# A change to a kernel

A Trainium2 kernel in Tile for eight cores. Each change is traced through the code before it is run; then its result is given, and at the end why.

## The inputs

From the reference program:

~~~python
kernel_name = 'mk_seq_preln_d1_jaxref_r2_0fa339'
~~~

The reference program's inputs, by name, type and shape, before any split over the cores:

~~~text
L0_attn_x: bfloat16 [2, 4096, 512]
L0_attn_ln_gamma: bfloat16 [512]
L0_attn_ln_beta: bfloat16 [512]
L0_attn_W_in: bfloat16 [2048, 512]
L0_attn_conv_w: bfloat16 [1024, 1, 4]
L0_attn_conv_b: bfloat16 [1024]
L0_attn_A_log: bfloat16 [1024, 16]
L0_attn_D_param: bfloat16 [1024]
L0_attn_W_xproj: bfloat16 [33, 1024]
L0_attn_W_dt: bfloat16 [1024, 33]
L0_attn_b_dt: bfloat16 [1024]
L0_attn_W_out: bfloat16 [512, 1024]
L0_ffn_cond: bfloat16 [4, 2048, 256]
L0_ffn_mask: bfloat16 [4, 2048]
L0_ffn_W_shared: bfloat16 [512, 512]
L0_ffn_W_expert: bfloat16 [512, 512]
L0_ffn_W_gate: bfloat16 [512, 7]
L0_ffn_bias: bfloat16 [512]
~~~

## The kernel

This version passes the check below. Parts that the changes do not touch are left out, as marked.

~~~python
from concourse import mybir
import concourse.bass as bass
DT = mybir.dt
ALU = mybir.AluOpType
ACTF = mybir.ActivationFunctionType
AX = mybir.AxisListType
BF = DT.bfloat16
FP = DT.float32
T = 512
NCH = 8
NS = 16
EPS = 1e-5
LIMIT = 9.9
def input_shard_spec():
    return {}
def clamped_layer(tc, ins, out):
    import contextlib
    nc = tc.nc
    V, S, G, PE = nc.vector, nc.scalar, nc.gpsimd, nc.tensor
    x_in = ins["L0_attn_x"]
    xpd = nc.dram_tensor("clamp_xp", [128, 33], FP)
    with contextlib.ExitStack() as es:
        cp = es.enter_context(tc.tile_pool(name="c_const", bufs=1))
        wk = es.enter_context(tc.tile_pool(name="c_wk", bufs=1))
        pm = es.enter_context(tc.psum_pool(name="c_ps", bufs=3))
        def load(shape, src, name):
            t = cp.tile(shape, BF, name=name)
            nc.sync.dma_start(out=t[:], in_=src)
            return t
        def f32(t, shape, name):
            r = cp.tile(shape, FP, name=name)
            V.tensor_copy(out=r[:], in_=t[:])
            return r
        idf = cp.tile([128, 128], FP, name="c_idf")
        G.memset(idf[:], 1.0)
        G.affine_select(out=idf[:], in_=idf[:], pattern=[[-1, 128]], compare_op=ALU.is_equal,
                        fill=0.0, base=0, channel_multiplier=1)
        ident = cp.tile([128, 128], BF, name="c_ident")
        V.tensor_copy(out=ident[:], in_=idf[:])
        mhalf = cp.tile([128, 1], FP, name="c_mhalf")
# ... lines 41 to 50 left out
        A = cp.tile([128, 8, NS], FP, name="c_A")
        S.activation(A[:], al[:], ACTF.Exp)
        V.tensor_scalar(out=A[:], in0=A[:], scalar1=-1.0, scalar2=None, op0=ALU.mult)
        iA = cp.tile([128, 8, NS], FP, name="c_iA")
        V.tensor_scalar(out=iA[:], in0=A[:], scalar1=1e-8, scalar2=None, op0=ALU.add)
        V.reciprocal(out=iA[:], in_=iA[:])
        def transposed(nm, src, rows, cols, name):
# ... lines 58 to 60 left out
            nat = wk.tile([p, nr, cols], BF, name=f"{name}_n", tag="c_nat")
            nc.sync.dma_start(out=nat[:], in_=src.rearrange("(j p) k -> p j k", p=p))
            t = cp.tile([pk, nk, rows], BF, name=name)
            for k in range(nk):
                for j in range(nr):
                    tp = pm.tile([pk, p], BF, name="c_tp", tag="c_tp")
                    PE.transpose(out=tp[:], in_=nat[:, j, k * pk:(k + 1) * pk], identity=ident[0:p, 0:p])
                    V.tensor_copy(out=t[:, k, j * p:(j + 1) * p], in_=tp[:])
            return t
        wiT = transposed("in", ins["L0_attn_W_in"][:], 2048, 512, "c_wiT")
        woT = transposed("out", ins["L0_attn_W_out"][:], 512, 1024, "c_woT")
# ... lines 72 to 75 left out
        h = cp.tile([128, 8, NS], FP, name="c_h")
        xpre = cp.tile([128, 8, 131], FP, name="c_xpre")
        def rows_of(ps_shape, lhs, rhs, n, name):
            ps = pm.tile(ps_shape, FP, name=name, tag="c_mm")
            for k in range(n):
                PE.matmul(ps[:], lhsT=lhs(k), rhs=rhs(k), start=(k == 0), stop=(k == n - 1))
            return ps
        def norm(src, dst, sc, off):
            bst = wk.tile([128, 6], FP, name="c_bst")
            V.bn_stats(out=bst[:], in_=src[:])
            mv = wk.tile([128, 2], FP, name="c_mv")
            V.bn_aggr(out=mv[:], in_=bst[:])
            rs = wk.tile([128, 1], FP, name="c_rs")
            V.tensor_scalar(out=rs[:], in0=mv[:, 1:2], scalar1=sc, scalar2=off, op0=ALU.mult, op1=ALU.add)
            G.tensor_tensor(out=rs[:], in0=rs[:], in1=mhalf[:], op=ALU.pow)
            V.tensor_scalar(out=dst[:], in0=src[:], scalar1=mv[:, 0:1], scalar2=rs[:, 0:1], op0=ALU.subtract, op1=ALU.mult)
        def tile_of_tokens(bb, t0):
            xt = wk.tile([128, 512], BF, name="c_xt")
            nc.sync.dma_start(out=xt[:], in_=x_in[bb, bass.ds(t0, 128), :])
            xn = wk.tile([128, 512], BF, name="c_xn")
            norm(xt, xn, 1.0 + EPS, EPS * EPS)
            xnT = wk.tile([128, 4, 128], BF, name="c_xnT")
            for k in range(4):
                tp = pm.tile([128, 128], BF, name="c_tp", tag="c_tp")
# ... lines 100 to 102 left out
            zs = wk.tile([128, 8, 128], FP, name="c_zs")
            for m in range(16):
                ps = rows_of([128, 128], lambda k: wiT[:, k, m * 128:(m + 1) * 128], lambda k: xnT[:, k, :], 4, "c_pi")
                if m < 8:
                    V.tensor_copy(out=xpre[:, m, 3:131], in_=ps[:])
                else:
                    S.activation(zs[:, m - 8, :], ps[:], ACTF.Silu)
            acc = wk.tile([128, 8, 128], FP, name="c_acc")
# ... lines 111 to 116 left out
            xs = wk.tile([128, 8, 128], BF, name="c_xs")
            S.activation(xs[:], acc[:], ACTF.Silu)
            ps = rows_of([128, 33], lambda k: xs[:, k, :], lambda k: wxT[:, k, :], 8, "c_px")
            xp = wk.tile([128, 33], FP, name="c_xp")
            V.tensor_copy(out=xp[:], in_=ps[:])
            nc.sync.dma_start(out=xpd[:], in_=xp[:])
            bc = wk.tile([128, 128, 33], FP, name="c_bc")
# ... lines 124 to 126 left out
            xpb = wk.tile([33, 128], BF, name="c_xpb")
            V.tensor_copy(out=xpb[:], in_=ps[:])
            dtt = wk.tile([128, 8, 128], FP, name="c_dt")
# ... lines 130 to 133 left out
            y = wk.tile([128, 8, 128], FP, name="c_y")
            W = 16
            for t1 in range(0, 128, W):
                ts = slice(t1, t1 + W)
                a = wk.tile([128, W, 8, NS], FP, name="c_a", bufs=2)
                v = wk.tile([128, W, 8, NS], FP, name="c_v", bufs=2)
                def over(t):
                    return t.unsqueeze(2).to_broadcast([128, W, NS])
                def state(t):
                    return t.unsqueeze(1).to_broadcast([128, W, NS])
                for m in range(8):
                    V.tensor_tensor(out=a[:, :, m, :], in0=over(dtt[:, m, ts]), in1=state(A[:, m, :]), op=ALU.mult)
# ... lines 146 to 151 left out
                for t in range(W):
                    V.tensor_tensor(out=a[:, t], in0=a[:, t], in1=h[:] if t == 0 else v[:, t - 1], op=ALU.mult)
                    V.tensor_tensor(out=v[:, t], in0=v[:, t], in1=a[:, t], op=ALU.add)
                    V.tensor_scalar(out=v[:, t], in0=v[:, t], scalar1=10.0, scalar2=-10.0, op0=ALU.min, op1=ALU.max)
                V.tensor_copy(out=h[:], in_=v[:, W - 1])
                for m in range(8):
                    V.tensor_tensor(out=a[:, :, m, :], in0=v[:, :, m, :], in1=bc[:, ts, 1 + NS:33], op=ALU.mult)
                    V.tensor_reduce(out=y[:, m, ts], in_=a[:, :, m, :], axis=AX.X, op=ALU.add)
            yz = wk.tile([128, 8, 128], BF, name="c_yz")
# ... lines 161 to 165 left out
            x2 = wk.tile([128, 512], FP, name="c_x2")
            V.tensor_tensor(out=x2[:], in0=ps[:], in1=xt[:], op=ALU.add)
            xf = wk.tile([128, 512], BF, name="c_xf")
            norm(x2, xf, 1.0, EPS)
            xfT = wk.tile([128, 4, 128], BF, name="c_xfT")
            for k in range(4):
                tp = pm.tile([128, 128], BF, name="c_tp", tag="c_tp")
# ... lines 173 to 175 left out
            lg = wk.tile([128, 8], FP, name="c_lg")
            V.memset(lg[:], -3.0e38)
            V.tensor_copy(out=lg[:, 0:7], in_=ps[:])
            m8 = wk.tile([128, 8], FP, name="c_m8")
            V.max(out=m8[:], in_=lg[:])
            nm = wk.tile([128, 1], FP, name="c_nm")
            V.tensor_scalar(out=nm[:], in0=m8[:, 0:1], scalar1=-1.0, scalar2=None, op0=ALU.mult)
            e2 = wk.tile([128, 2], FP, name="c_e2")
            S.activation(e2[:], m8[:, 0:2], ACTF.Exp, bias=nm[:])
            den = wk.tile([128, 1], FP, name="c_den")
# ... lines 186 to 188 left out
            ws = wk.tile([128, 1], FP, name="c_ws")
# ... lines 190 to 194 left out
            ot = wk.tile([128, 512], BF, name="c_ot")
# ... lines 196 to 202 left out
def kernel(tc, ins, outs):
    nc = tc.nc
    V, S, G, PE = nc.vector, nc.scalar, nc.gpsimd, nc.tensor
# ... lines 206 to 210 left out
    xgd = [nc.dram_tensor(f"xgd{c}", [8, 128, 512], BF) for c in range(NCH)]
    cd = [nc.dram_tensor(f"cd{c}", [NS, T], BF) for c in range(NCH)]
    og = [nc.dram_tensor(f"og{c}", [8, 128, 512], BF) for c in range(NCH)]
    import contextlib
    fp = tc.tile_pool(name="flag", bufs=1)
    es0 = contextlib.ExitStack()
    flag = es0.enter_context(fp).tile([1, 1], DT.int32, name="flag")
    with contextlib.ExitStack() as es:
        cp = es.enter_context(tc.tile_pool(name="const", bufs=1))
        pers = es.enter_context(tc.tile_pool(name="pers", bufs=1))
        wk = es.enter_context(tc.tile_pool(name="wk", bufs=2))
        sm = es.enter_context(tc.tile_pool(name="sm", bufs=4))
        ap_ = es.enter_context(tc.tile_pool(name="ap", bufs=10))
        gp = es.enter_context(tc.tile_pool(name="gp", bufs=3))
        psw = es.enter_context(tc.psum_pool(name="psw", bufs=3))
        psy = es.enter_context(tc.psum_pool(name="psy", bufs=2))
        psm = es.enter_context(tc.psum_pool(name="psm", bufs=3))
        rvd = [nc.dram_tensor(f"rvd{c}", [128, 8, 256], BF) for c in range(NCH - 1)]
        flags = pers.tile([1, 8, 1], FP, name="flags")
        rlast = pers.tile([128, 8, 256], BF, name="rlast")
        recv = rvd + [rlast]
        xpd = [nc.dram_tensor(f"xpd{c}", [8, 32, T], BF) for c in range(NCH)]
        xpe = [nc.dram_tensor(f"xpe{c}", [8, 1, T], BF) for c in range(NCH)]
        es.enter_context(tc.manual_schedule(engines={mybir.EngineType.PE, mybir.EngineType.Activation,
                                                     mybir.EngineType.DVE, mybir.EngineType.Pool, mybir.EngineType.SP}))
        x0 = [wk.tile([128, 512], BF, name="x0", tag="xt", bufs=4) for j in range(4)]
        win = wk.tile([128, 4, 512], BF, name="win", tag="wnat", bufs=1)
# ... lines 238 to 242 left out
        def load(shape, src, name, eng=None, dt=BF):
            t = cp.tile(shape, dt, name=name)
            (eng or nc.sync).dma_start(out=t[:], in_=src)
            return t
        def own(nm):
            return ins[nm][bass.ds(q * 256, 256)]
        al = load([128, 2, NS], own("L0_attn_A_log").rearrange("(m p) n -> p m n", p=128), "al", nc.scalar)
        xown = [None] * 3
        for c in (1, 2):
            xown[c] = cp.tile([128, 512], BF, name=f"xown{c}")
# ... lines 253 to 257 left out
        wxp = cp.tile([33, 256], BF, name="wxp")
# ... lines 259 to 267 left out
        idf = cp.tile([128, 128], FP, name="idf")
        ident = cp.tile([128, 128], BF, name="ident")
# ... lines 270 to 272 left out
        mhalf = cp.tile([128, 4], FP, name="mhalf")
        V.memset(mhalf[:], -0.5)
        lgs = cp.tile([128, 8], FP, name="lgs")
        V.memset(lgs[:], -3.0e38)
        mone = cp.tile([128, 1], FP, name="mone")
        V.memset(mone[:], -1.0)
        ones1 = cp.tile([1, 128], BF, name="ones1")
        V.memset(ones1[:], 1.0)
        dmat = cp.tile([128, 65], BF, name="dmat")
        V.memset(dmat[:], 0.0)
        V.tensor_copy(out=ident[:], in_=idf[:])
# ... lines 284 to 287 left out
        hm = cp.tile([128, 2], FP, name="hm")
        V.tensor_reduce(out=hm[:], in_=idf[:].rearrange("p (h r) -> p h r", h=2), axis=AX.X, op=ALU.add)
        drep = cp.tile([128, 65, NS], BF, name="drep")
        def ln_tiles(xts, res):
            n = len(xts)
            mv = sm.tile([128, 4, 2], FP, name="mv")
            for i, xt in enumerate(xts):
                bst = sm.tile([128, 6], FP, name="bst")
                V.bn_stats(out=bst[:], in_=xt[:])
                V.bn_aggr(out=mv[:, i, :], in_=bst[:])
            vv = sm.tile([128, 4], FP, name="vv")
            V.tensor_scalar(out=vv[:, 0:n], in0=mv[:, 0:n, 1], scalar1=1.0 + EPS, scalar2=EPS * EPS,
                            op0=ALU.mult, op1=ALU.add)
            rs = sm.tile([128, 4], FP, name="rs")
            G.tensor_tensor(out=rs[:, 0:n], in0=vv[:, 0:n], in1=mhalf[:, 0:n], op=ALU.pow)
            yield
            for i, xt in enumerate(xts):
                xn = wk.tile([128, 512], BF, name="xn")
                V.tensor_scalar(out=xn[:], in0=xt[:], scalar1=mv[:, i, 0:1], scalar2=rs[:, i:i + 1],
                                op0=ALU.subtract, op1=ALU.mult)
                tp = psm.tile([128, 4, 128], BF, name="tp", tag="mm")
# ... lines 309 to 312 left out
        def f32(src, shape, name):
            t = cp.tile(shape, FP, name=name)
            V.tensor_copy(out=t[:], in_=src)
            return t
        A = cp.tile([128, 2, NS], FP, name="A")
        iA = cp.tile([128, 2, NS], FP, name="iA")
        Am = cp.tile([128, 2, NS], FP, name="Am")
        xm = pers.tile([128, NCH, 4], FP, name="xm")
        bTs = pers.tile([128, 4 * NCH, NS], BF, name="bTs")
        iAb = cp.tile([128, 2, NS], BF, name="iAb")
        iAr = cp.tile([128, 2, NS], FP, name="iAr")
        wt = cp.tile([128, 4, 4, 128], BF, name="wt")
        biasx = cp.tile([128, 4], FP, name="biasx")
        cdg = cp.tile([128, 2, 4, 128], BF, name="cdg")
        idg = cp.tile([128, 2, NS, 128], BF, name="idg")
        wxT = cp.tile([128, 2, 33], BF, name="wxT")
        sel = cp.tile([128, 32], BF, name="sel")
        selF = cp.tile([128, 32], FP, name="selF")
        wdBC = cp.tile([128, 2, 128], BF, name="wdBC")
        wd0 = cp.tile([4, 2, 128], BF, name="wd0")
        iAT = cp.tile([NS, 2, 128], BF, name="iAT")
        def prep_in():
            bps = psy.tile([128, 4], FP, name="bps", tag="yp0", bufs=1)
            for k in range(4):
                tp = psm.tile([128, 4, 128], BF, name="tp", tag="mm")
                for m in range(4):
                    PE.transpose(out=tp[:, m, :], in_=win[:, m, k * 128:(k + 1) * 128], identity=ident[:])
                wraw = wk.tile([128, 4, 128], BF, name="wraw", tag="ot", bufs=2)
# ... lines 341 to 347 left out
        def prep_conv():
            for m in range(2):
                for k in range(4):
                    V.tensor_scalar(out=cdg[:, m, k, :], in0=ident[:], scalar1=cwf[:, m, k:k + 1], scalar2=None, op0=ALU.mult)
            tp = psm.tile([128, 2, 34], BF, name="tpx", tag="mm")
            for m in range(2):
                PE.transpose(out=tp[:, m, 0:33], in_=wxp[:, m * 128:(m + 1) * 128], identity=ident[0:33, 0:33])
            V.tensor_copy(out=wxT[:], in_=tp[:, :, 0:33])
        def prep_A():
            S.activation(A[:], al[:], ACTF.Exp)
            V.tensor_scalar(out=A[:], in0=A[:], scalar1=-1.0, scalar2=None, op0=ALU.mult)
            V.tensor_scalar(out=iA[:], in0=A[:], scalar1=1e-8, scalar2=None, op0=ALU.add)
            V.reciprocal(out=iA[:], in_=iA[:])
            V.tensor_scalar(out=Am[:], in0=A[:], scalar1=0.001, scalar2=None, op0=ALU.mult)
            V.tensor_copy(out=iAb[:], in_=iA[:])
            V.tensor_copy(out=iAr[:], in_=iAb[:])
        def prep_x():
            V.tensor_reduce(out=selF[:], in_=idf[:].rearrange("p (r n) -> p n r", n=32), axis=AX.X, op=ALU.add)
            V.tensor_copy(out=sel[:], in_=selF[:])
            rp = wk.tile([128, 2, 132], BF, name="rep", bufs=1)
# ... lines 368 to 371 left out
            for wid, src, dst in ((128, lambda m: rp[:, m, 0:128], wdBC), (4, lambda m: rp[:, m, 128:132], wd0),
                                  (NS, lambda m: iAb[:, m, :], iAT)):
                tp = psm.tile([wid, 2, 128], BF, name="tpw", tag="mm")
# ... lines 375 to 377 left out
        woT = cp.tile([128, 2, 512], BF, name="woT")
        wsT = cp.tile([128, 4, 512], BF, name="wsT")
        weT = cp.tile([128, 4, 512], BF, name="weT")
        carry = [cp.tile([128, NS], BF, name=f"carry{m}") for m in range(2)]
        def late_weights():
            for m in range(2):
                for n in range(NS):
                    G.tensor_scalar(out=idg[:, m, n, :], in0=ident[:], scalar1=iAr[:, m, n:n + 1], scalar2=None, op0=ALU.mult)
        def ffn_weights():
            yield 28
            for m in range(2):
                tp = psm.tile([128, 4, 128], BF, name="tp", tag="mm")
# ... lines 390 to 393 left out
            for i, (nm, dst) in enumerate((("L0_ffn_W_shared", wsT), ("L0_ffn_W_expert", weT))):
                src = wk.tile([128, 4, 512], BF, name="wffn", tag="wnat", bufs=1)
                nc.sync.dma_start(out=src[:], in_=ins[nm][:].rearrange("(j p) k -> p j k", p=128))
                yield 32 + i * 9
                for k in range(4):
                    tp = psm.tile([128, 4, 128], BF, name="tp", tag="mm")
# ... lines 400 to 409 left out
        def fe0(c):
# ... lines 411 to 413 left out
            else:
                xt = wk.tile([128, 512], BF, name="xt", tag="xt", bufs=4)
                nc.sync.dma_start(out=xt[:], in_=x_in[bass.ds(b, 1), bass.ds(q * 128 + c * T, 128), :].rearrange("o p f -> (o p) f"))
            yield 4
            mv = sm.tile([128, 2], FP, name="mv1")
            bst = sm.tile([128, 6], FP, name="bst")
            V.bn_stats(out=bst[:], in_=xt[:])
            yield 5
            V.bn_aggr(out=mv[:], in_=bst[:])
            yield 6
            vv = sm.tile([128, 1], FP, name="vv1")
            V.tensor_scalar(out=vv[:], in0=mv[:, 1:2], scalar1=1.0 + EPS, scalar2=EPS * EPS, op0=ALU.mult, op1=ALU.add)
            rs = sm.tile([128, 1], FP, name="rs1")
            G.tensor_tensor(out=rs[:], in0=vv[:], in1=mhalf[:, 0:1], op=ALU.pow)
            yield 12
            xn = wk.tile([128, 512], BF, name="xn")
            V.tensor_scalar(out=xn[:], in0=xt[:], scalar1=mv[:, 0:1], scalar2=rs[:, 0:1], op0=ALU.subtract, op1=ALU.mult)
            yield 13
            tp = psm.tile([128, 4, 128], BF, name="tp", tag="mm")
# ... lines 433 to 435 left out
            snd = wk.tile([128, 512], BF, name="xsnd", bufs=1)
# ... lines 437 to 440 left out
            xnT = wk.tile([128, 4, 4, 128], BF, name="xnT", bufs=2)
# ... lines 442 to 444 left out
        def in_proj_x(c, f=None):
# ... lines 446 to 448 left out
            xpre = wk.tile([128, 2, T + 3], BF, name="xpre", bufs=2)
            d["xpre"] = xpre
            if c == 0:
                V.memset(xpre[:, :, 0:3], 0.0)
            else:
                S.copy(xpre[:, :, 0:3], st[c - 1]["xpre"][:, :, T:T + 3])
            for m in range(2):
                ps = psm.tile([128, T], FP, name="ps_in", tag="mm")
# ... lines 457 to 461 left out
                if f is not None and m == 0:
                    next(f)
                S.activation(xpre[:, m, 3:T + 3], ps[:], ACTF.Identity, bias=biasx[:, m:m + 1])
        def pre_x(c, fn=ACTF.Identity):
            d = st[c]
            yield 7
            xs = wk.tile([128, 2, T], BF, name="xs", bufs=3)
            d["xs"] = xs
            for m in range(2):
                ps = psm.tile([128, T], FP, name="ps_cv", tag="mm")
# ... lines 472 to 477 left out
        def pre_z(c, fn=ACTF.Identity):
            d = st[c]
            yield 15
            zs = wk.tile([128, 2, T], BF, name="zs", bufs=4)
            d["zs"] = zs
            for m in range(2):
                ps = psm.tile([128, T], FP, name="ps_z", tag="mm")
# ... lines 485 to 490 left out
        def pre_dt(c, fn=ACTF.Identity):
            d = st[c]
            yield 19
            dtt = wk.tile([128, 2, T], FP, name="dtt")
            d["dt"] = dtt
            g, gD = d["g"]
            for m in range(2):
                ps = psm.tile([128, T], FP, name="ps_dt", tag="mm")
                PE.matmul(ps[:], lhsT=wdBC[:, m, :], rhs=g[:], start=True, stop=False)
                PE.matmul(ps[:], lhsT=wd0[:, m, :], rhs=gD[:], start=False, stop=True)
                yield 20 + m
                S.activation(dtt[:, m, :], ps[:], fn, bias=bdtf[:, m:m + 1])
        def act_group(cx, cz, cd_):
# ... lines 504 to 511 left out
            yield 21
            xp = xproj(cx) if cx is not None else None
            if xp is not None:
                next(xp)
                next(xp)
                next(xp)
            if cd_ is not None:
                dtt = st[cd_]["dt"]
# ... lines 520 to 525 left out
        def silu_x(c):
            yield 5
            xs = st[c]["xs"]
            S.activation(xs[:], xs[:], ACTF.Silu)
        def xproj(c):
# ... lines 531 to 533 left out
            ps = psm.tile([33, T], FP, name="ps_xp", tag="mm")
# ... lines 535 to 537 left out
            xpb = wk.tile([33, T], BF, name="xpb", bufs=1)
# ... lines 539 to 544 left out
            g = wk.tile([128, T], BF, name="g")
            gd = wk.tile([4, T], BF, name="gd")
# ... lines 547 to 549 left out
        def x_tr(c):
# ... lines 551 to 553 left out
            tp = psm.tile([128, 4, 2, 128], BF, name="tp_xT", tag="mm")
# ... lines 555 to 558 left out
            xT = wk.tile([128, 2, 4, 2, 128], BF, name="xT", bufs=3)
            S.activation(xT[:, 0], tp[:], ACTF.Copy, scale=hm[:, 0:1])
            if c == 0:
                V.tensor_scalar(out=xT[:, 1], in0=tp[:], scalar1=hm[:, 1:2], scalar2=None, op0=ALU.mult)
            else:
                S.activation(xT[:, 1], tp[:], ACTF.Copy, scale=hm[:, 1:2])
            d["xT"] = xT
        def token_max(c):
            for i in range(4):
                yield 20 + i
                mj = wk.tile([128, 2, 2, 128], BF, name="mj", tag="jk", bufs=1)
                V.tensor_scalar(out=mj[:], in0=st[c]["xT"][:, :, i], scalar1=0.2785, scalar2=None, op0=ALU.max, op1=ALU.max,
                                accum_out=xm[:, c, i:i + 1])
        def fe2(c):
# ... lines 573 to 575 left out
            psc = psm.tile([NS, T], FP, name="ps_c", tag="mm")
            PE.matmul(psc[:], lhsT=sel[:, 16:32], rhs=g[:], start=True, stop=True)
            psb = psm.tile([128, 4, NS], FP, name="ps_bt", tag="mm")
# ... lines 579 to 582 left out
            crow = wk.tile([NS, T], BF, name="crow", bufs=1)
# ... lines 584 to 589 left out
            bl = wk.tile([128, NS], BF, name="bl", bufs=3)
            V.tensor_tensor(out=bl[:], in0=drep[:, 64, :], in1=bT[:, 3, :], op=ALU.mult)
            d["bl"] = bl
            bd = wk.tile([128, 4, 65, NS], BF, name="bd")
# ... lines 594 to 597 left out
        def fe3(c):
# ... lines 599 to 601 left out
            psb2 = psm.tile([NS, T], FP, name="ps_b", tag="mm")
# ... lines 603 to 605 left out
            cbp = wk.tile([NS, T], BF, name="cbp", bufs=1)
            V.tensor_tensor(out=cbp[:], in0=psb2[:], in1=crow[:], op=ALU.mult)
            xg = wk.tile([128, 2, T], BF, name="xg", bufs=3)
            d["xg"] = xg
            yield 23
            for m in range(2):
                ps = psm.tile([128, T], FP, name="ps_g", tag="mm")
# ... lines 613 to 616 left out
        def load_cbc(c, ng):
            t = wk.tile([128, 4, T], BF, name="cbc", bufs=3)
            nc.sync.dma_start(out=t[:].rearrange("p n t -> p (n t)"),
                              in_=cd[c][ng * 4:ng * 4 + 4, :].rearrange("n t -> (n t)").partition_broadcast(128))
            st[c].setdefault("cbc", {})[ng] = t
        SL = [(c, ng, m, k) for c in range(NCH) for ng in range(4) for m in range(2) for k in range(4)]
        NSL = len(SL)
        LA, LW, LAG = 9, 2, 9
        at, wps, gts, cgs = {}, {}, {}, {}
        def emit_a(s):
            c, ng, m, k = SL[s]
            n = ng * 4 + k
            a = ap_.tile([128, T], FP, name="a")
            S.activation(a[:], st[c]["dt"][:, m, :], ACTF.Exp, scale=A[:, m, n:n + 1], bias=Am[:, m, n:n + 1])
            at[s] = a
        def emit_w(s):
# ... lines 633 to 635 left out
            wp = psw.tile([128, T], FP, name="wp")
            for i in range(8):
                w = 65 if i < 7 else 64
                PE.matmul(wp[:, i * 64:i * 64 + w], lhsT=d["xT"][:, i % 2, i // 2, m, :], rhs=d["bd"][:, i // 2, 0:w, n],
                          start=(i == 0), stop=(i == 7 and c == 0), skip_group_check=True)
# ... lines 641 to 646 left out
        def emit_scan(s):
# ... lines 648 to 650 left out
            if k == 0:
                gts[g] = gp.tile([128, 4, T], BF, name="gt")
            gt = gts[g]
            V.tensor_tensor_scan(out=gt[:, k, :], data0=wps.pop(s)[:], data1=at.pop(s)[:],
                                 initial=0.0, op0=ALU.add, op1=ALU.mult)
            if k % 2:
                if k == 1:
                    cgs[g] = gp.tile([128, 4, T], BF, name="cg", bufs=3)
                ks = slice(k - 1, k + 1)
                if c < NCH - 1:
                    G.tensor_copy(out=carry[m][:, n - 1:n + 1], in_=gt[:, ks, T - 1])
                E = V if c == NCH - 1 and ng == 3 and m == 1 else G
                E.tensor_tensor(out=cgs[g][:, ks, :], in0=gt[:, ks, :], in1=st[c]["cbc"][ng][:, ks, :], op=ALU.mult)
        def emit_y(s):
            c, ng, m, k = SL[s]
            n = ng * 4 + k
            d = st[c]
            if n == 0:
                d[("yp", m)] = psy.tile([128, T], FP, name=f"yp{m}", bufs=1)
                if m == 0:
                    d["yz"] = wk.tile([128, 2, T], BF, name="yz")
            yp = d[("yp", m)]
            PE.matmul(yp[:], lhsT=idg[:, m, n, :], rhs=cgs[s // 4][:, k, :], start=(n == 0), stop=False)
            if n == NS - 1:
                PE.matmul(yp[:], lhsT=ident[:], rhs=d["xg"][:, m, :], start=False, stop=True)
                def fin():
                    V.tensor_tensor(out=d["yz"][:, m, :], in0=yp[:], in1=d["zs"][:, m, :], op=ALU.mult)
                later.append([2, fin])
        later = []
        def run_later(all_=False):
            for e in list(later):
                e[0] -= 1
                if e[0] < 0 or all_:
                    later.remove(e)
                    e[1]()
        def be(c):
            d = st[c]
            fast = c >= NCH - 2
            last = c == NCH - 1
            xr = wk.tile([128, 512], BF, name="xr", bufs=2)
            for h in range(2):
                nc.sync.dma_start(out=xr[h * 64:(h + 1) * 64, :], in_=x_in[h, bass.ds(pid * 64 + c * T, 64), :])
            yield 12
            snd = wk.tile([128, 8, 4, 64], BF, name="snd", tag="wnat", bufs=1)
            for j in range(4):
                ps = psm.tile([128, T], FP, name="ps_o", tag="mm")
                for m in range(2):
                    PE.matmul(ps[:], lhsT=woT[:, m, j * 128:(j + 1) * 128], rhs=d["yz"][:, m, :], start=(m == 0), stop=(m == 1))
                yield 13 + j
                (V.tensor_copy if last and j % 2 else S.copy)(snd[:, :, j, :], ps[:].rearrange("p (s t) -> p s t", s=8))
            n = cc.remote_dma_broadcast_einops(recv[c][:], snd[:].rearrange("p s j t -> p s (j t)"), remote_sem=sems[4 * c + 2],
                                               rearrange="R p S f -> S p R f")
            yield 25
            cc.wait_inc(sems[4 * c + 2], n, acquire=[recv[c][:]])
            if last:
                rt = rlast
            else:
                rt = wk.tile([128, 16, 2, 64], BF, name="rt", bufs=1)
                for h in range(2):
                    nc.sync.dma_start(out=rt[:, :, h, :], in_=recv[c][:, h * 4:h * 4 + 4, :].rearrange("p r (j t) -> p (r j) t", j=4))
            yield 29
            ps = psm.tile([128, 512], FP, name="ps_x2", tag="mm")
            PE.matmul(ps[:], lhsT=ident[:], rhs=xr[:], start=True, stop=False, skip_group_check=True)
            for r in range(4):
                for j in range(4):
                    if not last:
                        PE.matmul(ps[:, j * 128:(j + 1) * 128], lhsT=rt[:, r * 4 + j].rearrange("p h t -> p (h t)"), rhs=ident[:],
                                  start=False, stop=(r == 3 and j == 3), skip_group_check=True)
                        continue
                    for h in range(2):
                        PE.matmul(ps[h * 64:(h + 1) * 64, j * 128:(j + 1) * 128], lhsT=rt[:, h * 4 + r, j * 64:(j + 1) * 64], rhs=ident[:],
                                  start=False, stop=(h == 1 and r == 3 and j == 3), skip_group_check=True)
                yield 30 + r
            x2 = wk.tile([128, 512], FP, name="x2", bufs=1)
            SE = V if fast else G
            nmu = sm.tile([128, 1], FP, name="nmu")
            rs = sm.tile([128, 1], FP, name="rs2")
            vv = sm.tile([128, 1], FP, name="vv2")
            xf = wk.tile([128, 512], BF, name="xf", bufs=1)
            yield 34
            if fast:
                bst = sm.tile([128, 6], FP, name="bst")
                mv = sm.tile([128, 2], FP, name="mv1")
                S.copy(x2[:], ps[:])
                V.bn_stats(out=bst[:], in_=ps[:])
                V.bn_aggr(out=mv[:], in_=bst[:])
                V.tensor_scalar(out=vv[:], in0=mv[:, 1:2], scalar1=EPS, scalar2=None, op0=ALU.add)
                G.tensor_tensor(out=rs[:], in0=vv[:], in1=mhalf[:, 0:1], op=ALU.pow)
                V.tensor_scalar(out=xf[:], in0=x2[:], scalar1=mv[:, 0:1], scalar2=rs[:, 0:1], op0=ALU.subtract, op1=ALU.mult)
            else:
                s1 = sm.tile([128, 1], FP, name="s1")
                S.activation(x2[:], ps[:], ACTF.Identity, accum_out=s1[:])
                yield 35
                G.tensor_scalar(out=nmu[:], in0=s1[:], scalar1=-1.0 / 512, scalar2=None, op0=ALU.mult)
                yield 37
                jk = wk.tile([128, 512], BF, name="jk", bufs=1)
                s2 = sm.tile([128, 1], FP, name="s2")
                S.activation(jk[:], x2[:], ACTF.Square, bias=nmu[:], accum_out=s2[:])
                yield 39
                G.tensor_scalar(out=vv[:], in0=s2[:], scalar1=1.0 / 512, scalar2=EPS, op0=ALU.mult, op1=ALU.add)
                G.tensor_tensor(out=rs[:], in0=vv[:], in1=mhalf[:, 0:1], op=ALU.pow)
                G.tensor_scalar(out=xf[:], in0=x2[:], scalar1=nmu[:, 0:1], scalar2=rs[:, 0:1], op0=ALU.add, op1=ALU.mult)
            yield 34 if fast else 42
            tp = psm.tile([128, 4, 128], BF, name="tp", tag="mm")
            for k in range(4):
                PE.transpose(out=tp[:, k, :], in_=xf[:, k * 128:(k + 1) * 128], identity=ident[:])
            yield 34 if fast else 44
            xfT = wk.tile([128, 4, 128], BF, name="xfT", bufs=1)
            S.copy(xfT[:], tp[:])
            yield 35 if fast else 45
            pg = psm.tile([128, 7], FP, name="ps_gate", tag="mm")
            for k in range(4):
                PE.matmul(pg[:], lhsT=xfT[:, k, :], rhs=wg[:, k, :], start=(k == 0), stop=(k == 3))
            yield 36 if fast else 46
            lg = lgs
            S.copy(lg[:, 0:7], pg[:])
            def shared():
                p1 = psm.tile([128, 512], FP, name="ps_sh", tag="mm")
                for k in range(4):
                    PE.matmul(p1[:], lhsT=xfT[:, k, :], rhs=wsT[:, k, :], start=(k == 0), stop=False)
                    if k == 1:
                        yield 37 if fast else 55
                PE.matmul(p1[:], lhsT=ones1[:], rhs=fb[:], start=False, stop=True)
                d["p1"] = p1
            if fast:
                yield from shared()
            else:
                yield 48
            m8 = sm.tile([128, 8], FP, name="m8")
            V.max(out=m8[:], in_=lg[:])
            nm = sm.tile([128, 1], FP, name="nm")
            SE.tensor_scalar(out=nm[:], in0=m8[:, 0:1], scalar1=-1.0, scalar2=None, op0=ALU.mult)
            yield 38 if fast else 50
            e2 = sm.tile([128, 2], FP, name="e2")
            S.activation(e2[:], m8[:, 0:2], ACTF.Exp, bias=nm[:])
            if not fast:
                yield 54
                yield from shared()
                yield 56
            sh = wk.tile([128, 512], FP, name="sh", bufs=1)
            S.copy(sh[:], d["p1"][:])
            yield 38 if fast else 57
            p2 = psm.tile([128, 512], FP, name="ps_ex", tag="mm")
            for k in range(4):
                PE.matmul(p2[:], lhsT=xfT[:, k, :], rhs=weT[:, k, :], start=(k == 0), stop=(k == 3))
                if k == 1:
                    yield 39 if fast else 58
            yield 40 if fast else 59
            den = sm.tile([128, 1], FP, name="den")
            SE.tensor_tensor(out=den[:], in0=e2[:, 0:1], in1=e2[:, 1:2], op=ALU.add)
            if fast:
                V.reciprocal(out=den[:], in_=den[:])
            else:
                G.tensor_tensor(out=den[:], in0=den[:], in1=mone[:], op=ALU.pow)
            ew = sm.tile([128, 2], FP, name="ew")
            SE.tensor_scalar(out=ew[:], in0=e2[:], scalar1=den[:, 0:1], scalar2=None, op0=ALU.mult)
            wsum = sm.tile([128, 1], FP, name="wsum")
            SE.tensor_tensor(out=wsum[:], in0=ew[:, 0:1], in1=ew[:, 1:2], op=ALU.add)
            SE.tensor_tensor(out=sh[:], in0=sh[:], in1=x2[:], op=ALU.add)
            yield 41 if fast else 64
            ot = wk.tile([128, 512], BF, name="ot")
            V.scalar_tensor_tensor(out=ot[:], in0=p2[:], scalar=wsum[:, 0:1], in1=sh[:], op0=ALU.mult, op1=ALU.add)
            n = cc.remote_dma_broadcast_einops(og[c][:], ot[:], remote_sem=sems[4 * c + 3], repeat="R p f -> S R p f")
            yield 47 if fast else 69
            cc.wait_inc(sems[4 * c + 3], n, acquire=[og[c][:]])
            for h in range(2):
                nc.sync.dma_start(out=out[h, c * T:(c + 1) * T, :].rearrange("(r p) f -> r p f", r=8),
                                  in_=og[c][:, h * 64:(h + 1) * 64, :])
        def run(g):
            for _ in g:
                pass
        xnT0 = wk.tile([128, 4, 4, 128], BF, name="xnT", bufs=2)
        ln0 = ln_tiles(x0, [xnT0[:, j].rearrange("p a b -> p (a b)") for j in range(4)])
        st[0]["xnT"] = xnT0
        f1 = fe0(1)
        f2 = fe0(2)
        next(ln0)
        prep_A()
        gamf = f32(gam[:], [128, 4], "gamf")
        for k in range(4):
            next(f1)
        cwf = f32(cw[:], [128, 2, 4], "cwf")
        cbf = f32(cb[:], [128, 2], "cbf")
        pi = prep_in()
        for k in range(4):
            next(pi)
            next(ln0)
        run(pi)
        run(ln0)
        next(f1)
        next(f1)
        run(in_proj_x(0, f1))
        prep_conv()
        run(pre_x(0, ACTF.Silu))
        bdtf = f32(bdt[:], [128, 2], "bdtf")
        dpf = f32(dp[:], [128, 2], "dpf")
        for k in range(4):
            next(f2)
        prep_x()
        V.tensor_copy(out=drep[:], in_=dmat[:].unsqueeze(2).to_broadcast([128, 65, NS]))
        xp0 = xproj(0)
        for k in range(3):
            next(xp0)
        late_weights()
        run(f1)
        run(pre_z(0, ACTF.Silu))
        next(f2)
        next(f2)
        run(x_tr(0))
        run(xp0)
        fe20 = fe2(0)
        for k in range(3):
            next(fe20)
        next(f2)
        next(fe20)
        dt0 = pre_dt(0, ACTF.Softplus)
        for k in range(3):
            next(dt0)
        run(fe20)
        run(dt0)
        st[0]["dtok"] = True
        ip1 = in_proj_x(1)
        for k in range(5):
            next(ip1)
        for ng in range(3):
            load_cbc(0, ng)
        run(f2)
        streams = []
        def step(s):
            for e in list(streams):
                while e[0] <= s:
                    try:
                        e[0] = e[2] + next(e[1])
                    except StopIteration:
                        streams.remove(e)
                        break
        def start(g, base):
            streams.append([base + next(g), g, base])
        def bound():
            yield 2
            tp = psm.tile([NS, 2, 128], FP, name="ps_ia", tag="mm")
            for m in range(2):
                PE.transpose(out=tp[:, m, :], in_=iA[:, m, :], identity=idf[:])
            yield 3
            im = sm.tile([NS, 1], FP, name="im")
            V.tensor_reduce(out=im[:], in_=tp[:].rearrange("p a b -> p (a b)"), axis=AX.X, op=ALU.min)
            dg = sm.tile([NS, NS], FP, name="dg")
            V.tensor_scalar(out=dg[:], in0=idf[0:NS, 0:NS], scalar1=im[:, 0:1], scalar2=-1.0, op0=ALU.mult, op1=ALU.mult)
            o16 = sm.tile([NS, 128], FP, name="o16", bufs=1)
            V.memset(o16[:], 1.0)
            yield 4
            pr = psm.tile([128, NS], FP, name="ps_ir", tag="mm")
            PE.matmul(pr[:], lhsT=o16[:], rhs=dg[:], start=True, stop=True)
            yield 5
            ir = sm.tile([128, NS], FP, name="ir", bufs=1)
            V.tensor_copy(out=ir[:], in_=pr[:])
            bm = sm.tile([128, NCH, 4], FP, name="bm", bufs=1)
            ba = wk.tile([128, NCH * 4, NS], BF, name="ba", tag="jk", bufs=1)
            G.tensor_tensor(out=ba[:], in0=bTs[:], in1=ir[:].unsqueeze(1).to_broadcast([128, NCH * 4, NS]), op=ALU.mult)
            yield 10
            V.tensor_reduce(out=bm[:].rearrange("p a b -> p (a b)"), in_=ba[:], axis=AX.X, op=ALU.max, apply_absolute_value=True)
            V.tensor_tensor(out=bm[:], in0=bm[:], in1=xm[:], op=ALU.mult)
            mx = sm.tile([128, 1], FP, name="mx")
            V.tensor_reduce(out=mx[:], in_=bm[:].rearrange("p a b -> p (a b)"), axis=AX.X, op=ALU.max)
            yield 15
            tq = psm.tile([1, 128], FP, name="ps_mx", tag="mm")
            PE.transpose(out=tq[:], in_=mx[:], identity=idf[:])
            yield 16
            m1 = sm.tile([1, 1], FP, name="m1")
            V.tensor_reduce(out=m1[:], in_=tq[:], axis=AX.X, op=ALU.max)
            n = cc.remote_dma_broadcast_einops(flags[:], m1[:], remote_sem=sems[4 * NCH], repeat="R p f -> S p R f")
            yield 22
            cc.wait_inc(sems[4 * NCH], n, acquire=[flags[:]])
            V.tensor_reduce(out=m1[:], in_=flags[:].rearrange("p r f -> p (r f)"), axis=AX.X, op=ALU.max)
            V.tensor_scalar(out=flag[:], in0=m1[:], scalar1=LIMIT, scalar2=None, op0=ALU.is_gt)
        next_a = next_w = 0
        for c in range(NCH):
            B = c * 32
            o = [6] + [0] * 9
            if c == 0:
                streams.append([0, ip1, 0])
                start(fe3(0), -18)
                start(pre_x(1), -7)
                start(silu_x(1), 0)
                start(xproj(1), -14)
                start(pre_z(1), -3)
                start(token_max(0), 0)
                o = [16, 9, 2, 1, 1, -1, 2, 3, 2, 6]
            if c + 1 < NCH:
                start(fe2(c + 1), B + o[0])
                start(x_tr(c + 1), B + o[1])
                start(token_max(c + 1), B + o[1])
            if c + 2 < NCH:
                start(in_proj_x(c + 2), B + o[2])
                start(pre_x(c + 2), B + o[3])
                start(pre_z(c + 2), B + o[4])
            if c + 1 < NCH:
                start(pre_dt(c + 1), B + o[5])
                zz = [cz for cz in ((1, 2) if c == 0 else (c + 2,)) if cz < NCH]
                start(act_group(c + 2 if c + 2 < NCH else None, zz, c + 1), B + o[6])
                start(fe3(c + 1), B + o[7])
            if c + 3 < NCH:
                start(fe0(c + 3), B + o[9])
            if c == 0:
                start(ffn_weights(), B)
            if c > 0:
                start(be(c - 1), B)
            if c == NCH - 1:
                start(bound(), B)
                be_last = be(NCH - 1)
                next(be_last)
            for j in range(32):
                s = B + j
                while next_w < NSL and next_w <= s + LW and (next_w // 32 == c or j >= 32 - LW):
                    emit_w(next_w)
                    next_w += 1
                while next_a < NSL and next_a <= s + min(LA, 2 + s // 2) and "dtok" in st[SL[next_a][0]] and not hold[0]:
                    emit_a(next_a)
                    next_a += 1
                step(s)
                emit_scan(s)
                run_later()
                if j % 8 == 6 and s > 8:
                    nxt = c * 4 + j // 8 + 2
                    if nxt < NCH * 4:
                        load_cbc(nxt // 4, nxt % 4)
                if s >= LAG:
                    emit_y(s - LAG)
        for s in range(NSL - LAG, NSL):
            emit_y(s)
            run_later(True)
            step(NSL + s - NSL + LAG)
        step(10 ** 6)
        run(be_last)
    doubt = nc.values_load(flag[:], min_val=0, max_val=1)
    es0.close()
    with tc.If(doubt != 0):
        clamped_layer(tc, ins, out)
~~~

## The check

Each version is built for the chip and then run in the instruction-level simulator with its race detector on. The run must end, and the outputs must be finite and agree with the reference within bounds. A version can fail by a data race, a semaphore race, a deadlock, NaN or inf, wrong values, a read of memory that it has not written, or a refusal by the build. The simulator fills memory that was never written with NaN and refuses most reads of bytes that still belong to an earlier tile. Tile gives a tile its slot at its first write; tiles of one tag take their slots in the order in which the code first writes them, while other ready work may be reordered; a deadlock over slots is found when the kernel is built.

## Change 1, to the kernel above

~~~diff
--- before.py
+++ after.py
@@ -687,6 +687,8 @@
             d = st[c]
             fast = c >= NCH - 2
             last = c == NCH - 1
+            def E(n, k=9):
+                return n - k if c == NCH - 3 else n
             xr = wk.tile([128, 512], BF, name="xr", bufs=2)
             for h in range(2):
                 nc.sync.dma_start(out=xr[h * 64:(h + 1) * 64, :], in_=x_in[h, bass.ds(pid * 64 + c * T, 64), :])
@@ -700,7 +702,7 @@
                 (V.tensor_copy if last and j % 2 else S.copy)(snd[:, :, j, :], ps[:].rearrange("p (s t) -> p s t", s=8))
             n = cc.remote_dma_broadcast_einops(recv[c][:], snd[:].rearrange("p s j t -> p s (j t)"), remote_sem=sems[4 * c + 2],
                                                rearrange="R p S f -> S p R f")
-            yield 25
+            yield 21 if fast else E(25, 4)
             cc.wait_inc(sems[4 * c + 2], n, acquire=[recv[c][:]])
             if last:
                 rt = rlast
@@ -708,7 +710,7 @@
                 rt = wk.tile([128, 16, 2, 64], BF, name="rt", bufs=1)
                 for h in range(2):
                     nc.sync.dma_start(out=rt[:, :, h, :], in_=recv[c][:, h * 4:h * 4 + 4, :].rearrange("p r (j t) -> p (r j) t", j=4))
-            yield 29
+            yield 23 if fast else E(29, 6)
             ps = psm.tile([128, 512], FP, name="ps_x2", tag="mm")
             PE.matmul(ps[:], lhsT=ident[:], rhs=xr[:], start=True, stop=False, skip_group_check=True)
             for r in range(4):
@@ -720,19 +722,19 @@
                     for h in range(2):
                         PE.matmul(ps[h * 64:(h + 1) * 64, j * 128:(j + 1) * 128], lhsT=rt[:, h * 4 + r, j * 64:(j + 1) * 64], rhs=ident[:],
                                   start=False, stop=(h == 1 and r == 3 and j == 3), skip_group_check=True)
-                yield 30 + r
+                yield 24 + r // 2 if fast else E(30, 6) + r
             x2 = wk.tile([128, 512], FP, name="x2", bufs=1)
             SE = V if fast else G
             nmu = sm.tile([128, 1], FP, name="nmu")
             rs = sm.tile([128, 1], FP, name="rs2")
             vv = sm.tile([128, 1], FP, name="vv2")
             xf = wk.tile([128, 512], BF, name="xf", bufs=1)
-            yield 34
+            yield 26 if fast else E(34)
             if fast:
                 bst = sm.tile([128, 6], FP, name="bst")
                 mv = sm.tile([128, 2], FP, name="mv1")
+                V.bn_stats(out=bst[:], in_=ps[:])
                 S.copy(x2[:], ps[:])
-                V.bn_stats(out=bst[:], in_=ps[:])
                 V.bn_aggr(out=mv[:], in_=bst[:])
                 V.tensor_scalar(out=vv[:], in0=mv[:, 1:2], scalar1=EPS, scalar2=None, op0=ALU.add)
                 G.tensor_tensor(out=rs[:], in0=vv[:], in1=mhalf[:, 0:1], op=ALU.pow)
@@ -740,28 +742,28 @@
             else:
                 s1 = sm.tile([128, 1], FP, name="s1")
                 S.activation(x2[:], ps[:], ACTF.Identity, accum_out=s1[:])
-                yield 35
+                yield E(35)
                 G.tensor_scalar(out=nmu[:], in0=s1[:], scalar1=-1.0 / 512, scalar2=None, op0=ALU.mult)
-                yield 37
+                yield E(37)
                 jk = wk.tile([128, 512], BF, name="jk", bufs=1)
                 s2 = sm.tile([128, 1], FP, name="s2")
                 S.activation(jk[:], x2[:], ACTF.Square, bias=nmu[:], accum_out=s2[:])
-                yield 39
+                yield E(39)
                 G.tensor_scalar(out=vv[:], in0=s2[:], scalar1=1.0 / 512, scalar2=EPS, op0=ALU.mult, op1=ALU.add)
                 G.tensor_tensor(out=rs[:], in0=vv[:], in1=mhalf[:, 0:1], op=ALU.pow)
                 G.tensor_scalar(out=xf[:], in0=x2[:], scalar1=nmu[:, 0:1], scalar2=rs[:, 0:1], op0=ALU.add, op1=ALU.mult)
-            yield 34 if fast else 42
+            yield 27 if fast else E(42)
             tp = psm.tile([128, 4, 128], BF, name="tp", tag="mm")
             for k in range(4):
                 PE.transpose(out=tp[:, k, :], in_=xf[:, k * 128:(k + 1) * 128], identity=ident[:])
-            yield 34 if fast else 44
+            yield 28 if fast else E(44)
             xfT = wk.tile([128, 4, 128], BF, name="xfT", bufs=1)
             S.copy(xfT[:], tp[:])
-            yield 35 if fast else 45
+            yield 29 if fast else E(45)
             pg = psm.tile([128, 7], FP, name="ps_gate", tag="mm")
             for k in range(4):
                 PE.matmul(pg[:], lhsT=xfT[:, k, :], rhs=wg[:, k, :], start=(k == 0), stop=(k == 3))
-            yield 36 if fast else 46
+            yield 29 if fast else E(46)
             lg = lgs
             S.copy(lg[:, 0:7], pg[:])
             def shared():
@@ -769,33 +771,33 @@
                 for k in range(4):
                     PE.matmul(p1[:], lhsT=xfT[:, k, :], rhs=wsT[:, k, :], start=(k == 0), stop=False)
                     if k == 1:
-                        yield 37 if fast else 55
+                        yield 30 if fast else E(55)
                 PE.matmul(p1[:], lhsT=ones1[:], rhs=fb[:], start=False, stop=True)
                 d["p1"] = p1
             if fast:
                 yield from shared()
             else:
-                yield 48
+                yield E(48)
             m8 = sm.tile([128, 8], FP, name="m8")
             V.max(out=m8[:], in_=lg[:])
             nm = sm.tile([128, 1], FP, name="nm")
             SE.tensor_scalar(out=nm[:], in0=m8[:, 0:1], scalar1=-1.0, scalar2=None, op0=ALU.mult)
-            yield 38 if fast else 50
+            yield 31 if fast else E(50)
             e2 = sm.tile([128, 2], FP, name="e2")
             S.activation(e2[:], m8[:, 0:2], ACTF.Exp, bias=nm[:])
             if not fast:
-                yield 54
+                yield E(54)
                 yield from shared()
-                yield 56
+                yield E(56)
             sh = wk.tile([128, 512], FP, name="sh", bufs=1)
             S.copy(sh[:], d["p1"][:])
-            yield 38 if fast else 57
+            yield 31 if fast else E(57)
             p2 = psm.tile([128, 512], FP, name="ps_ex", tag="mm")
             for k in range(4):
                 PE.matmul(p2[:], lhsT=xfT[:, k, :], rhs=weT[:, k, :], start=(k == 0), stop=(k == 3))
                 if k == 1:
-                    yield 39 if fast else 58
-            yield 40 if fast else 59
+                    yield 31 if fast else E(58)
+            yield 32 if fast else E(59)
             den = sm.tile([128, 1], FP, name="den")
             SE.tensor_tensor(out=den[:], in0=e2[:, 0:1], in1=e2[:, 1:2], op=ALU.add)
             if fast:
@@ -807,11 +809,11 @@
             wsum = sm.tile([128, 1], FP, name="wsum")
             SE.tensor_tensor(out=wsum[:], in0=ew[:, 0:1], in1=ew[:, 1:2], op=ALU.add)
             SE.tensor_tensor(out=sh[:], in0=sh[:], in1=x2[:], op=ALU.add)
-            yield 41 if fast else 64
+            yield 32 if fast else E(64)
             ot = wk.tile([128, 512], BF, name="ot")
             V.scalar_tensor_tensor(out=ot[:], in0=p2[:], scalar=wsum[:, 0:1], in1=sh[:], op0=ALU.mult, op1=ALU.add)
             n = cc.remote_dma_broadcast_einops(og[c][:], ot[:], remote_sem=sems[4 * c + 3], repeat="R p f -> S R p f")
-            yield 47 if fast else 69
+            yield 36 if fast else E(69)
             cc.wait_inc(sems[4 * c + 3], n, acquire=[og[c][:]])
             for h in range(2):
                 nc.sync.dma_start(out=out[h, c * T:(c + 1) * T, :].rearrange("(r p) f -> r p f", r=8),
@@ -923,7 +925,7 @@
             cc.wait_inc(sems[4 * NCH], n, acquire=[flags[:]])
             V.tensor_reduce(out=m1[:], in_=flags[:].rearrange("p r f -> p (r f)"), axis=AX.X, op=ALU.max)
             V.tensor_scalar(out=flag[:], in0=m1[:], scalar1=LIMIT, scalar2=None, op0=ALU.is_gt)
-        next_a = next_w = 0
+        next_a = next_w = next_y = 0
         for c in range(NCH):
             B = c * 32
             o = [6] + [0] * 9
@@ -974,12 +976,15 @@
                     nxt = c * 4 + j // 8 + 2
                     if nxt < NCH * 4:
                         load_cbc(nxt // 4, nxt % 4)
-                if s >= LAG:
-                    emit_y(s - LAG)
-        for s in range(NSL - LAG, NSL):
-            emit_y(s)
+                while next_y <= s - max(LAG - max(0, s - NSL + 18) // 3, 4):
+                    emit_y(next_y)
+                    next_y += 1
+        while next_y < NSL:
+            emit_y(next_y)
+            next_y += 1
             run_later(True)
-            step(NSL + s - NSL + LAG)
+        for k in range(5):
+            next(be_last)
         step(10 ** 6)
         run(be_last)
     doubt = nc.values_load(flag[:], min_val=0, max_val=1)
~~~

### Trace

1. The hunks in order:
 - `be` gains a local `E(n, k=9)`, which subtracts k only for c == 5.
 - Yields move for c = 5 and for the fast cases (6, 7). This shifts `rt`, `ps_x2`, `x2`, `xf`, `jk`, `xfT`, `lgs`, `sh`, `ot`, the psm tag "mm", and the waits on `sems[4*c+2]` and `sems[4*c+3]`.
 - In the fast branch `V.bn_stats` of `ps` now precedes `S.copy(x2, ps)`.
 - `next_y` is added, and `emit_y` runs under a shrinking lag near the end (tags cg, yp0, yp1, yz).
 - The tail drops its `step` calls, adds five `next(be_last)`, then keeps `step(10 ** 6)` and `run(be_last)`.
 No shape, semaphore number or index inside an instruction changes.

2. Name clash. Does `E` in `be` collide with `E = V if ... else G`? That one is local to `emit_scan`, and `be` uses no other `E`. It is only a Python number helper, so nothing reaches an engine.

3. Schedule times. A stream is resumed at base + yield, and `step` walks `streams` in start order. be(4) has base 160 and is unshifted. be(5) has base 192, be(6) base 224.
 - be(5): wait 213, `ps_x2` from 215, row yields 24..27 up to 219, `x2` 219, `jk` 220, `xf` 222, transposes 225, `xfT` 227, gate 228, `lgs` 229, max 231, shared 237 and 238, `sh` 239, p2 240 and 241, den block 242, `ot` 247, final wait 252.
 - be(6): snd 236..240, wait 245, `ps_x2` 247, `x2` 250, tp 251, `xfT` 252, pg and `lgs` 253, shared 253 and 254, `nm` and p2 at 255, the rest past 255.
 Yields that go down (27, then `E(34)` = 25) merely continue at once.

4. Single-slot tile `x2`. Is be(5)'s write emitted before be(4)'s last read? be(4) reads it in `SE.tensor_tensor(out=sh[:], in0=sh[:], in1=x2[:]...)` after `yield 59`: s = 219. be(5) writes it after `E(34)`, also s = 219. be(4) was appended one chunk earlier, so `for e in list(streams)` runs it first at 219. The read comes before the write in program order; ScalarE then waits on GpSimd, whose operands (`e2`, `sh`) were emitted earlier. There is no cycle, though the margin is zero steps. For be(6), the write at 250 follows be(5)'s read at 242.

5. Other single-slot tiles, previous last use against next first write:
 - `rt`: be(4) 192 / be(5) 213; be(5) 218 / be(6) 245.
 - `xf`: 202 / 222; 225 / 250.
 - `xfT`: 218 / 227; 241 / 252.
 - `lgs`: 208 / 229; 231 / 253.
 - `sh`: 224 / 239; 247 / 255.
 - `jk` tag: `mj` of token_max(7) at 212..215, `jk` at 220, `ba` written at 229 and read at 234. Nothing writes the tag between 229 and 234.
 Every pair is ordered the safe way.

6. `xr` has two slots. xr(7) is loaded by `next(be_last)` at s = 224 and needs xr(5) free. Its matmul is now at 215 (221 before), earlier than 224.

7. PSUM tag "mm", three slots, while be(5) overlaps be(4). At 215 p1(4) finishes, fe3(7) opens `ps_g`, and be(5) opens `ps_x2`: three live. At 216 `S.copy(sh[:], d["p1"][:])` frees p1 before later streams run. At 217 p2(4) opens and lives to 224; `ps_x2` is freed at 219. One slot remains for others. The eviction lines of fe2 and fe3 are left out, so a longer hold there cannot be ruled out from print; `crow` must leave `ps_c` before fe3's `cbp`, which precedes 215.
 Later: `ps_ia` 226–227, tp(5) 225–227, `pr` and pg 228–229, p1(5) 237–239, `ps_o` 236–240, `tq` 239–240, p2(5) 240–247. At 240 the live set is p2(5), `ps_o` j=3 and `tq`, three. At 247 be(5) reads p2 before be(6) opens `ps_x2`.

8. The `bn_stats` swap. Both engines read the same bank. The Trainium skill's PSUM page makes simultaneous reads of one bank and quadrant a collision, but Tile orders two engines on one bank, in either code order. `bst` is written before `bn_aggr`, and `x2` before `xf`.

9. `emit_y`. For s ≤ 240, `max(0, s-238)//3` is 0, so lag 9 and one call per step: s = 9 gives index 0, as before. At 241 lag 8, 244 lag 7, 247 lag 6, 250 lag 5, 253 lag 4; at 255 index 251 is reached. Can a `cg` be read before it is written? `emit_scan(s)` precedes, and a pair is produced at odd k, so index s-4 has its partner by s-3. That is emitted. The three `cg` slots are held for less time than before. The fin of chunk 6 (index 223, emitted at 232) is untouched, so be(6)'s `yz` at 236 is ready.

10. Tail. Indices 252..255 remain, and each iteration ends in `run_later(True)`; index 251's fin (m = 0) runs in the first, index 255's in the last. So `yz` of chunk 7 is complete before be_last uses it. The five `next` calls take be_last from `yield 12` to 13, 14, 15, 16 and 21: four `ps_o` and the send are emitted. `snd` reuses tag wnat after be(6)'s send at 240, whose receipt was waited on at 245.

11. Is p2 of be(6) still held across those four `ps_o`? Yes: it is written at 255, and its reader `V.scalar_tensor_tensor` comes in `step(10 ** 6)`. With three slots, `ps_o` 0 and 1 take the other two, `ps_o` 2 takes 0's after its S copy, and `ps_o` 3 takes 1's after its V copy. If slots were a strict ring, `ps_o` 2 would need p2's slot, and VectorE's j = 3 copy stands before p2's reader, making a cycle. Tile allocates from a free pool instead, which hands out a released slot. The two remaining slots suffice, and p1 was read into `sh` earlier.

12. Remaining streams and semaphores. At the end of the loop only be(6) is open; bound ended at 246 and be(5) at 252. `step(10 ** 6)` finishes be(6), then be_last waits on its own `sems[30]` and `sems[31]`. Each chunk has its own semaphores, and every core emits the same order: sends precede their waits.

13. Weighing. Every moved write follows the previous tile's last read in program order, and arithmetic is unchanged. The riskiest place is p2 held across four `ps_o` in three slots, closed by free-pool allocation; next is `x2` at 219, closed by stream order in `for e in list(streams)`. The forecast is a pass, the residual risk being a slot deadlock.

Verdict before the run: it passes the check (chance of passing: 80 in 100).

### Result

The version passed the check.

## Why change 1 passed

A near version deadlocked:

~~~text
concourse.bass_interp.DeadlockException: Deadlock detected!
Tile sh_6503 (needed by I-6504, InstTensorCopy from kernel.py::791) is waiting for a slot of tag 'sh' (without tag= or offset=, a tile's tag is its name) of pool 'wk' (bufs=1); all of that tag's slots are held by sh_6360.
Tile ps_o_6522 (needed by I-6523, InstMatmult from kernel.py::698) is waiting for a slot of tag 'mm' of pool 'psm' (bufs=3); all of that tag's slots are held by ps_ex_6384, ps_ex_6505, ps_sh_6484.
If the tiles on a line above must be live at the same time, raise bufs= for their tag or give some of them another tag.
[cut]
~~~

From that version to this one (the hunks that bear on the fault; 6 others are left out):

~~~diff
--- before.py
+++ after.py
@@ -688,4 +688,6 @@
             fast = c >= NCH - 2
             last = c == NCH - 1
+            def E(n, k=9):
+                return n - k if c == NCH - 3 else n
             xr = wk.tile([128, 512], BF, name="xr", bufs=2)
             for h in range(2):
@@ -776,25 +778,25 @@
                 yield from shared()
             else:
-                yield 48
+                yield E(48)
             m8 = sm.tile([128, 8], FP, name="m8")
             V.max(out=m8[:], in_=lg[:])
             nm = sm.tile([128, 1], FP, name="nm")
             SE.tensor_scalar(out=nm[:], in0=m8[:, 0:1], scalar1=-1.0, scalar2=None, op0=ALU.mult)
-            yield 31 if fast else 50
+            yield 31 if fast else E(50)
             e2 = sm.tile([128, 2], FP, name="e2")
             S.activation(e2[:], m8[:, 0:2], ACTF.Exp, bias=nm[:])
             if not fast:
-                yield 54
+                yield E(54)
                 yield from shared()
-                yield 56
+                yield E(56)
             sh = wk.tile([128, 512], FP, name="sh", bufs=1)
             S.copy(sh[:], d["p1"][:])
-            yield 31 if fast else 57
+            yield 31 if fast else E(57)
             p2 = psm.tile([128, 512], FP, name="ps_ex", tag="mm")
             for k in range(4):
                 PE.matmul(p2[:], lhsT=xfT[:, k, :], rhs=weT[:, k, :], start=(k == 0), stop=(k == 3))
                 if k == 1:
-                    yield 31 if fast else 58
-            yield 32 if fast else 59
+                    yield 31 if fast else E(58)
+            yield 32 if fast else E(59)
             den = sm.tile([128, 1], FP, name="den")
             SE.tensor_tensor(out=den[:], in0=e2[:, 0:1], in1=e2[:, 1:2], op=ALU.add)
@@ -808,9 +810,9 @@
             SE.tensor_tensor(out=wsum[:], in0=ew[:, 0:1], in1=ew[:, 1:2], op=ALU.add)
             SE.tensor_tensor(out=sh[:], in0=sh[:], in1=x2[:], op=ALU.add)
-            yield 32 if fast else 64
+            yield 32 if fast else E(64)
             ot = wk.tile([128, 512], BF, name="ot")
             V.scalar_tensor_tensor(out=ot[:], in0=p2[:], scalar=wsum[:, 0:1], in1=sh[:], op0=ALU.mult, op1=ALU.add)
             n = cc.remote_dma_broadcast_einops(og[c][:], ot[:], remote_sem=sems[4 * c + 3], repeat="R p f -> S R p f")
-            yield 36 if fast else 69
+            yield 36 if fast else E(69)
             cc.wait_inc(sems[4 * c + 3], n, acquire=[og[c][:]])
             for h in range(2):
~~~

The deciding pair is `sh` (`bufs=1`) and p2, in PSUM tag "mm" (three slots), both held until the last reader `V.scalar_tensor_tensor(out=ot[:], in0=p2[:], ..., in1=sh[:], ...)`. In `be(5)`, base 192, that reader follows `E(64)` = 55, so it is emitted at 247. `be(6)` writes its own `sh` and `p2` at 255 (224 + 31). `be(5)`'s slots are therefore given back by an instruction issued before `be(6)` asks for them.

The near version keeps 64, so `be(5)`'s reader falls at 256, past the last step 255. It is emitted in `step(10 ** 6)`, after the five `next(be_last)`. The message fits: `sh_6503` (`be(6)`) waits for `sh_6360` (`be(5)`); `ps_sh_6484` cannot be copied out; `ps_ex_6384` and `ps_ex_6505` hold the other "mm" slots; so `ps_o_6522` finds none. By the printed code the ring closes because VectorE's copy of `be_last`'s `ps_o` for j = 1 stands in front of `be(5)`'s reader on the same in-order queue; the message is cut before naming it.

Rule, from the code and the message: under `manual_schedule` a single-slot tile's last reader must not wait, on any queue, behind the next tile's write or what that write holds up; issuing it earlier, as here, is the safe order.

On a chip. No chip run of this version is shown, and a pass in the simulator leaves that open.

The trace in hindsight. Step 5 decided it with `sh` "247 / 255", together with step 7's p2(5) ending at 247.

Step 3 is false in "`nm` and p2 at 255": `shared()` resumes at 254 and `V.max` and `nm` follow there; `e2`, `sh` and p2 come at 255.

Step 10 is false in "whose receipt was waited on at 245": `wait_inc` only declares the incoming count for `recv[6]`, holds no engine, and says nothing about this core's `snd` being read.

Step 11's cycle shape is the near version's, but the free pool has two slots to give there only because `be(5)`'s reader stands at 247. Step 13 ranks `x2` and `be(6)`'s p2 above `be(5)`'s pair.

Step 7 left the evictions of fe2 and fe3 open; the pass settles the slots.

To carry over. When yields of overlapping generators are shifted, work out each single-slot tile's last reader and the next chunk's first writer as absolute steps. Check too what is emitted after the loop, since a reader pushed past the last step lands behind the tail's instructions.
